# A change to a kernel

A Trainium2 kernel in raw Bass. Each change is traced through the code before it is run; then its result is given, and at the end why.

## The kernel

This version passes the check below. Parts that the changes do not touch are left out, as marked.

~~~python
import concourse.bass as bass
from concourse import mybir
from contextlib import ExitStack
F32 = mybir.dt.float32
BF16 = mybir.dt.bfloat16
ALU = mybir.AluOpType
ACT = mybir.ActivationFunctionType
AX = mybir.AxisListType
P = 128
HEADS = 16
LN_EPS = 1e-5
PARTS = 3
GH = 4
DVE_BANKS = 4
def cross_attention_moe(nc, x, ctx, Wq, Wk, Wv, Wo, Wg, ln_scale, ln_bias, W1, b1, W2, b2, out):
    B, N, D = x.shape
    L = ctx.shape[1]
    C = D // HEADS
    NB, LB = N // P, L // P
    GROUPS = HEADS // GH
    BANKS = GH * LB // 2
    KROWS = PARTS * PARTS * C
    TERM = PARTS * C
    E, H = b1.shape
    EH = E * H
    HB = EH // P
    T = B * NB
    SCALE = float(D) ** -0.5
    RING = DVE_BANKS
    LASTG = B * GROUPS
# ... lines 31 to 34 left out
    with ExitStack() as stack:
        def sb(name, shape, dt=F32):
            return stack.enter_context(nc.sbuf_tensor(name, shape, dt))
# ... lines 38 to 41 left out
        ident = sb("ident", [P, P])
        ident_bf = sb("ident_bf", [P, P], BF16)
        w_in = sb("w_in", [P, 4, D])
        w_t = sb("w_t", [P, 4, D])
        x_all = sb("x_all", [P, B, NB, D])
        x2_all = sb("x2_all", [P, B, NB, D])
        ctx_in = sb("ctx_in", [P, LB, D])
        ctx_t = sb("ctx_t", [P, L])
# ... lines 50 to 52 left out
        minus_half = sb("minus_half", [P, T])
        eps = sb("eps", [P, NB])
        zero = sb("zero", [P, 1])
        xn = sb("xn", [P, NB, D])
        xn_t = sb("xn_t", [P, N])
        kf = sb("kf", [P, L])
        qf = sb("qf", [P, N])
        k_rest = sb("k_rest", [P, L])
        q_rest = sb("q_rest", [P, N])
        k_parts = sb("k_parts", [P, PARTS, L], BF16)
        q_parts = sb("q_parts", [P, PARTS, N], BF16)
        k_stack = sb("k_stack", [P, HEADS, L], BF16)
        q_stack = sb("q_stack", [P, HEADS, N], BF16)
        v_ones = sb("v_ones", [P, LB, HEADS, C + 1])
        v_hat = sb("v_hat", [P, GROUPS, GH, LB, 32])
# ... lines 68 to 72 left out
        recip_den = sb("recip_den", [P, NB, GH])
        o_n = sb("o_n", [P, NB, D])
        o_t = sb("o_t", [P, N])
        wg_t = sb("wg_t", [P, E])
        scale_t = sb("scale_t", [P, E])
        bias_t = sb("bias_t", [P, E])
        w1_raw = sb("w1_raw", [P, E, H])
        w1_s = sb("w1_s", [P, E, H])
# ... lines 81 to 94 stand in the diff
        top = sb("top", [P, 4])
# ... lines 96 to 135 stand in the diff
            if not isinstance(value, int) or value > 0:
                eng.wait_ge(semaphore, value)
# ... lines 138 to 157 stand in the diff
            def load_ctx(b):
                sp.dma_start(ctx_in[:, :, :], ctx[b].rearrange("(k p) d -> p k d", p=P)).then_inc(ctx_loaded, 16)
            def heads_of(half):
                return slice(half * HALF, (half + 1) * HALF)
            def load_k(half):
                kd = k_parts_dram.rearrange("b (c h) l -> (b c) h l", h=HEADS)[:, heads_of(half), :]
                for a in range(PARTS):
                    sp.dma_start(k_stack[a * TERM:(a + 1) * TERM, heads_of(half), :], kd).then_inc(half_loaded[half], 16)
            def load_q(half):
                qd = q_parts_dram.rearrange("a b (c h) n -> (a b c) h n", h=HEADS)[:, heads_of(half), :]
                sp.dma_start(q_stack[0:KROWS, heads_of(half), :], qd).then_inc(half_loaded[half], 16)
            def store_k(b):
                sp.wait_ge(k_parts_ready, b + 1)
                sp.dma_start(k_parts_dram.rearrange("b p l -> p b l"), k_parts[:, :, :]).then_inc(k_stored, 16)
                sp.wait_ge(k_stored, (b + 1) * 16)
            def store_q(b):
                sp.wait_ge(q_parts_ready, b + 1)
# ... lines 175 to 182 stand in the diff
                sp.dma_start(x_all[:, b, :, :], x[b].rearrange("(s p) d -> p s d", p=P)).then_inc(x_rest_loaded, 16)
            sp.wait_ge(ctx_transposed, 1)
            load_ctx(1)
            store_k(0)
# ... lines 187 to 191 left out
            with nc.allow_non_contiguous_dma(reason="small weights"):
                sp.dma_start(wg_t[:, :], Wg.rearrange("e d -> d e")).then_inc(small_loaded, 16)
# ... lines 194 to 199 left out
            def batch(b, more):
# ... lines 201 to 203 left out
                sp.wait_ge(half1_loaded, (b + 1) * 16 * LOADS)
                store_k(b + 1)
                sp.wait_ge(scores_ready, (b * GROUPS + 2) * BANKS)
                load_k(0)
                store_q(b + 1)
                load_q(0)
                sp.wait_ge(scores_ready, (b * GROUPS + 4) * BANKS)
                load_k(1)
                load_q(1)
# ... lines 213 to 218 stand in the diff
                             y_sb[:, c % 2, :, :]).then_inc(y_stored[c % 2], 16)
            for stored in y_stored:
                sp.wait_ge(stored, 16 * (T // 8))
# ... lines 222 to 272 stand in the diff
                slot = g
                pool.tensor_tensor(
                    v_hat[:, slot, :, :, 0:C + 1],
                    v_ones[:, :, GH * g:GH * g + GH, :].rearrange("p l h c -> p h l c"),
# ... lines 277 to 328 stand in the diff
                for s in range(NB):
                    dve.bn_aggr(mean_var[:, s, :], stats[:, s, :]).then_inc(moments_ready, 1)
            def x_norm(b):
                dve.wait_ge(moments_ready, 2 * (b + 1))
                dve.wait_ge(rstd_ready, b + 1)
                need(dve, xn_transposed, b)
                for s in range(NB):
                    ins = dve.tensor_scalar(xn[:, s, :], x_all[:, b, s, :], mean_var[:, s, 0:1], rstd[:, s:s + 1],
                                            ALU.subtract, ALU.mult)
                ins.then_inc(xn_ready, 1)
            def copy_ctx_t(b):
                dve.wait_ge(ctx_transposed, b + 1)
                need(dve, v_projected, b)
                dve.tensor_copy(ctx_t[:, :], TB[:, :]).then_inc(ctx_t_ready, 1)
            def copy_k(b):
                dve.wait_ge(k_projected, b + 1)
                need(dve, k_parts_ready, b)
                dve.tensor_copy(kf[:, :], PB[:, :]).then_inc(k_copied, 1)
            def copy_xn_t(b):
                dve.wait_ge(xn_transposed, b + 1)
                need(dve, q_projected, b)
                dve.tensor_copy(xn_t[:, :], TB[:, 0:N]).then_inc(xn_t_ready, 1)
            def copy_q(b):
                dve.wait_ge(q_projected, b + 1)
                need(dve, q_parts_ready, b)
                dve.tensor_scalar(qf[:, :], PB[:, 0:N], SCALE, None, ALU.mult).then_inc(q_copied, 1)
            def copy_v(b):
                dve.wait_ge(v_projected, b + 1)
# ... lines 357 to 375 stand in the diff
                    if k == 3 and live(G - 2):
                        dve.wait_ge(pv_done, G - 1)
                        need(dve, o_transposed, G - 2)
                        dve.tensor_copy(o_sb[:, :], O[:, 0:N]).then_inc(o_copied, 1)
                    if k == 7 and live(G - 2):
                        g2 = (g - 2) % GROUPS
# ... lines 382 to 387 left out
                        dve.tensor_tensor(
                            o_n[:, :, g2 * GH * C:(g2 + 1) * GH * C].rearrange("p s (h c) -> p s h c", h=GH),
                            o_view[:, :, :, 0:C],
                            recip_den[:, :, :].unsqueeze(3).to_broadcast([P, NB, GH, C]),
                            ALU.mult).then_inc(o_normed, 1)
                    if k == 3 and live(G - 1):
                        slot = (g - 1) % GROUPS
# ... lines 395 to 417 stand in the diff
                                dve.wait_ge(o_t_transposed, b)
                                dve.tensor_copy(o_t[:, :], TB[:, 0:N]).then_inc(o_t_copied, 1)
                            if k == 5:
                                dve.wait_ge(wo_projected, b)
# ... lines 422 to 459 stand in the diff
                dve.tensor_tensor(first[:, :, :], logits[:, :, :], top[:, :].unsqueeze(2).to_broadcast([P, 4, E]),
                                  ALU.is_equal).then_inc(first_done, 1)
                dve.wait_ge(first_done, 2 * c + 1)
                dve.tensor_tensor(first[:, :, :], first[:, :, :], order[:, :].unsqueeze(1).to_broadcast([P, 4, E]),
                                  ALU.mult).then_inc(first_done, 1)
# ... lines 465 to 493 stand in the diff
                if not live(G):
                    return
                slot = g
                for k in range(BANKS):
                    act.wait_ge(max_ready, G * BANKS + k + 1)
                    for j in range(2):
                        hq, lb = k // 2, 2 * (k % 2) + j
                        i = hq * LB + lb
                        ins = act.activation(expd[:, slot, hq, lb, :], S[k % RING][:, j * N:(j + 1) * N], ACT.Exp,
                                             bias=neg_max[:, k, j:j + 1], scale=1.0,
# ... lines 504 to 538 stand in the diff
                for s in range(NB):
                    ins = transpose(TB[:, s * P:(s + 1) * P], xn[:, s, :])
                ins.then_inc(xn_transposed, 1)
            def project_q(b):
# ... lines 543 to 557 stand in the diff
                for k in range(BANKS):
                    if live(G):
                        if k == 0 and g == 0:
                            pe.wait_ge(half0_loaded, (b + 1) * 16 * LOADS)
                        if k == 0 and g == GROUPS // 2:
                            pe.wait_ge(half1_loaded, (b + 1) * 16 * LOADS)
                        need(pe, exps_done, G * BANKS + k + 1 - RING)
                        h = GH * g + k // 2
                        for j in range(2):
                            lb = 2 * (k % 2) + j
                            ins = pe.matmul(S[k % RING][:, j * N:(j + 1) * N],
                                            k_stack[0:KROWS, h, lb * P:(lb + 1) * P],
                                            q_stack[0:KROWS, h, :], start=True, stop=True)
                        ins.then_inc(scores_ready, 1)
                    if k == 5 and live(G - 2):
                        pe.wait_ge(o_copied, G - 1)
                        need(pe, o_normed, G - 2)
                        for s in range(NB):
# ... lines 576 to 592 stand in the diff
                            pe.wait_ge(o_normed, G - 2)
                            for s in range(NB):
                                ins = transpose(TB[:, s * P:(s + 1) * P], o_n[:, s, :])
                            ins.then_inc(o_t_transposed, 1)
                        if k == 4:
                            pe.wait_ge(o_t_copied, b)
                            for s in range(NB):
                                ins = pe.matmul(TB[:, s * P:(s + 1) * P], o_t[:, s * P:(s + 1) * P], w_t[:, 3, :],
                                                start=True, stop=True)
                            ins.then_inc(wo_projected, 1)
                    lag = 1 if k >= PV_FROM else 2
                    lb = k - PV_FROM + (lag - 1) * BANKS
                    if lb < LB and live(G - lag):
                        slot = (g - lag) % GROUPS
                        if lb == 0:
                            pe.wait_ge(v_hat_ready, G)
                            need(pe, o_copied, G - 1)
                        for hq in range(GH):
                            ins = pe.matmul(O[32 * hq:32 * hq + 32, 0:N], v_hat[:, slot, hq, lb, :],
                                            expd[:, slot, hq, lb, :], start=(lb == 0), stop=(lb == LB - 1),
# ... lines 613 to 673 stand in the diff
    import numpy as _np
    import concourse.bacc as _bacc
    from concourse import mybir as _mybir
# ... lines 677 to 688 left out
~~~

## The check

Each version is built for the chip and then run in the instruction-level simulator with its race detector on. The run must end, and the outputs must be finite and agree with the reference within bounds. A version can fail by a data race, a semaphore race, a deadlock, NaN or inf, wrong values, a read of memory that it has not written, or a refusal by the build. The simulator fills memory that was never written with NaN and refuses most reads of bytes that still belong to an earlier tile.

## Change 1, to the kernel above

~~~diff
--- before.py
+++ after.py
@@ -81,14 +81,14 @@
         b1_col = sb("b1_col", [P, HB])
         w2_sb = sb("w2_sb", [P, HB, D])
         b2_sb = sb("b2_sb", [E, D])
+        b2_rest = sb("b2_rest", [E, D])
+        b2_split = sb("b2_split", [E, PARTS, D], BF16)
+        b2_parts = sb("b2_parts", [PARTS * E, D], BF16)
         own = sb("own", [P, HB, E])
         ones_e = sb("ones_e", [P, HB, E])
         own_bias = sb("own_bias", [P, HB, E])
         bias_sum = sb("bias_sum", [P, HB])
         hid_bias = sb("hid_bias", [P, HB])
-        fstats = sb("fstats", [P, T, 6])
-        fmv = sb("fmv", [P, T, 2])
-        frow = sb("frow", [P, 6, T])
         xh = sb("xh", [P, 4, D])
         xh_t = sb("xh_t", [P, 2, 512])
         logits = sb("logits", [P, 4, E])
@@ -96,40 +96,44 @@
         first = sb("first", [P, 4, E])
         ftop = sb("ftop", [P, 4])
         order = sb("order", [P, E])
-        onehot = sb("onehot", [P, 4, E], BF16)
+        onehot = sb("onehot", [P, 2, 4, PARTS, E], BF16)
         hid = sb("hid", [P, 2, HB, 512])
         hid_m = sb("hid_m", [P, 2, HB, 512])
-        mask_t = sb("mask_t", [E, 2, 512])
-        mask_bf = sb("mask_bf", [E, 2, 512], BF16)
+        mask_bf = sb("mask_bf", [PARTS * E, 2, 512], BF16)
         expand = sb("expand", [E, HB, P], BF16)
+        stats2 = sb("stats2", [P, NB, 6])
+        mean_var2 = sb("mean_var2", [P, NB, 2])
+        f_tmp = sb("f_tmp", [P, 6, NB])
+        ffn_scale = sb("ffn_scale", [P, B, NB])
+        ffn_mean = sb("ffn_mean", [P, B, NB])
         y_sb = sb("y_sb", [P, 2, 4, D])
         S = [bank(f"scores{i}") for i in range(RING)]
         O = bank("o_acc")
         TB = bank("transposes")
         PB = bank("projections")
         M = bank("mixed")
-        (consts_ready, ident0, w_loaded, x0_loaded, x_rest_loaded, ctx_loaded, small_loaded, w_transposed,
+        (consts_ready, ident_ready, filled, v_filled, ffn_consts, stats2_done, moments2_ready, w_loaded, x0_loaded, x_rest_loaded, ctx_loaded, small_loaded, w_transposed,
          w_ready, stats_done, moments_ready, eps_added, rstd_ready, xn_ready, xn_transposed, xn_t_ready,
          ctx_transposed, ctx_t_ready, k_projected, k_copied, q_projected, q_copied, v_projected, v_copied,
          k_split, q_split, k_parts_ready, q_parts_ready, k_stored, q_stored, half0_loaded, half1_loaded,
          scores_ready, max_ready, exps_done, recip_ready, v_hat_ready, pv_done, o_copied, o_transposed,
          den_ready, o_normed, o_t_transposed, o_t_copied, wo_projected, x2_ready) = [
             sem(n) for n in (
-                "consts_ready ident0 w_loaded x0_loaded x_rest_loaded ctx_loaded small_loaded w_transposed "
+                "consts_ready ident_ready filled v_filled ffn_consts stats2_done moments2_ready w_loaded x0_loaded x_rest_loaded ctx_loaded small_loaded w_transposed "
                 "w_ready stats_done moments_ready eps_added rstd_ready xn_ready xn_transposed xn_t_ready "
                 "ctx_transposed ctx_t_ready k_projected k_copied q_projected q_copied v_projected v_copied "
                 "k_split q_split k_parts_ready q_parts_ready k_stored q_stored half0_loaded half1_loaded "
                 "scores_ready max_ready exps_done recip_ready v_hat_ready pv_done o_copied o_transposed "
                 "den_ready o_normed o_t_transposed o_t_copied wo_projected x2_ready").split()]
-        (f_stats, f_moments, f_small, xh_ready, xh_transposed, xh_t_ready, hid_projected, gelu_done,
+        (f_small, xh_ready, xh_transposed, xh_t_ready, hid_projected, gelu_done,
          logits_projected, logits_copied, top_done, first_done, ftop_done, onehot_ready, masks_projected, mask_t_ready,
          hid_masked, y_projected, y_ready, y_stored0, y_stored1, w1_scaled, bias_projected, bias_masked, bias_summed,
-         hid_bias_ready) = [
+         hid_bias_ready, b2_stage, b2_split_ready, b2_parts_loaded) = [
             sem(n) for n in (
-                "f_stats f_moments f_small xh_ready xh_transposed xh_t_ready hid_projected gelu_done "
+                "f_small xh_ready xh_transposed xh_t_ready hid_projected gelu_done "
                 "logits_projected logits_copied top_done first_done ftop_done onehot_ready masks_projected mask_t_ready "
                 "hid_masked y_projected y_ready y_stored0 y_stored1 w1_scaled bias_projected bias_masked bias_summed "
-                "hid_bias_ready").split()]
+                "hid_bias_ready b2_stage b2_split_ready b2_parts_loaded").split()]
         half_loaded = (half0_loaded, half1_loaded)
         y_stored = (y_stored0, y_stored1)
         def need(eng, semaphore, value):
@@ -138,20 +142,45 @@
         AHEAD = 3
         PV_FROM = 6
         LOOPS = B - 2
-        def schedule(eng, step):
+        SMALL = 8
+        def schedule(eng, step, before=None):
             for G in range(AHEAD):
+                if G == 2 and before is not None:
+                    before()
                 step(G, 0, G)
             with eng.Fori(0, LOOPS) as r:
                 for i in range(AHEAD, AHEAD + GROUPS):
                     step(r * GROUPS + i, r + i // GROUPS, i % GROUPS)
-            for G in range(LOOPS * GROUPS + AHEAD, LASTG + AHEAD):
+            for G in range(LOOPS * GROUPS + AHEAD, LASTG):
                 step(G, G // GROUPS, G % GROUPS)
+        def finish_with(front, back, eng, step):
+            step(LASTG, B, 0)
+            front(0)
+            step(LASTG + 1, B, 1)
+            front(1)
+            step(LASTG + 2, B, 2)
+            back(0)
+            for c in range(2, T // 4):
+                front(c)
+                back(c - 1)
+            back(T // 4 - 1)
         def stages_next(G):
             return not isinstance(G, int) or G // GROUPS + 1 < B
+        def norms_ahead(G):
+            return not isinstance(G, int) or G // GROUPS + 2 < B
         def finishes(G):
             return not isinstance(G, int) or G >= GROUPS
         def live(G):
             return not isinstance(G, int) or 0 <= G < LASTG
+        def split(eng, full, rest, parts, stage_done, ready, b):
+            zeros = zero[0:full.shape[0], :].to_broadcast([full.shape[0], full.shape[1]])
+            eng.tensor_tensor(parts[:, 0, :], full[:, :], zeros, ALU.add).then_inc(stage_done, 1)
+            eng.wait_ge(stage_done, 3 * b + 1)
+            eng.tensor_tensor(rest[:, :], full[:, :], parts[:, 0, :], ALU.subtract).then_inc(stage_done, 1)
+            eng.wait_ge(stage_done, 3 * b + 2)
+            eng.tensor_tensor(parts[:, 1, :], rest[:, :], zeros, ALU.add).then_inc(stage_done, 1)
+            eng.wait_ge(stage_done, 3 * b + 3)
+            eng.tensor_tensor(parts[:, 2, :], rest[:, :], parts[:, 1, :], ALU.subtract).then_inc(ready, 1)
         block = stack.enter_context(nc.Block())
         @block.sync
         def _(sp):
@@ -175,8 +204,8 @@
                 for t in range(PARTS):
                     sp.dma_start(q_parts_dram[:, t].rearrange("a p n -> p a n"), q_parts[:, :, :]).then_inc(q_stored, 16)
                 sp.wait_ge(q_stored, (b + 1) * 16 * PARTS)
+            load_ctx(0)
             sp.dma_start(x_all[:, 0, :, :], x[0].rearrange("(s p) d -> p s d", p=P)).then_inc(x0_loaded, 16)
-            load_ctx(0)
             for i, w in enumerate((Wq, Wk, Wv, Wo)):
                 sp.dma_start(w_in[:, i, :], w).then_inc(w_loaded, 16)
             for b in range(1, B):
@@ -213,6 +242,9 @@
             with sp.Fori(0, B - 2) as b:
                 batch(b, True)
             batch(B - 2, False)
+            sp.wait_ge(b2_split_ready, 1)
+            for a in range(PARTS):
+                sp.dma_start(b2_parts[a * E:(a + 1) * E, :], b2_split[:, a, :]).then_inc(b2_parts_loaded, 16)
             for c in range(T // 4):
                 sp.wait_ge(y_ready, c + 1)
                 sp.dma_start(out[2 * c:2 * c + 2].rearrange("b (s p) d -> p (b s) d", p=P),
@@ -222,51 +254,29 @@
         @block.gpsimd
         def _(pool):
             for m in (ident, ident_bf):
-                pool.memset(m[:, :], 0.0).then_inc(ident0, 1)
-            pool.memset(own[:, :, :], 1.0).then_inc(ident0, 1)
-            pool.memset(expand[:, :, :], 1.0).then_inc(ident0, 1)
+                pool.memset(m[:, :], 0.0).then_inc(filled, 1)
+            pool.wait_ge(filled, 2)
+            for m in (ident, ident_bf):
+                pool.affine_select(out=m[:, :], in_=m[:, :], compare_op=ALU.not_equal, fill=1.0, base=0,
+                                   pattern=[[-1, P]], channel_multiplier=1).then_inc(ident_ready, 1)
             pool.memset(minus_half[:, :], -0.5).then_inc(consts_ready, 1)
             pool.memset(eps[:, :], LN_EPS).then_inc(consts_ready, 1)
             pool.memset(zero[:, :], 0.0).then_inc(consts_ready, 1)
-            pool.memset(v_hat[:, :, :, :, :], 0.0).then_inc(consts_ready, 1)
-            pool.memset(v_ones[:, :, :, :], 1.0).then_inc(consts_ready, 1)
-            for e in range(E):
-                pool.memset(order[:, e:e + 1], float(E - e)).then_inc(consts_ready, 1)
-            pool.wait_ge(ident0, 4)
-            for m in (ident, ident_bf):
-                pool.affine_select(out=m[:, :], in_=m[:, :], compare_op=ALU.not_equal, fill=1.0, base=0,
-                                   pattern=[[-1, P]], channel_multiplier=1).then_inc(consts_ready, 1)
-            pool.affine_select(out=own[:, :, :], in_=own[:, :, :], compare_op=ALU.is_ge, fill=0.0, base=0,
-                               pattern=[[P, HB], [-H, E]], channel_multiplier=1).then_inc(ident0, 1)
-            pool.affine_select(out=expand[:, :, :], in_=expand[:, :, :], compare_op=ALU.is_ge, fill=0.0, base=0,
-                               pattern=[[P, HB], [1, P]], channel_multiplier=-H).then_inc(ident0, 1)
-            pool.wait_ge(ident0, 6)
-            pool.affine_select(out=expand[:, :, :], in_=expand[:, :, :], compare_op=ALU.is_ge, fill=0.0, base=H - 1,
-                               pattern=[[-P, HB], [-1, P]], channel_multiplier=H).then_inc(consts_ready, 1)
-            pool.affine_select(out=own[:, :, :], in_=own[:, :, :], compare_op=ALU.is_ge, fill=0.0, base=H - 1,
-                               pattern=[[-P, HB], [H, E]], channel_multiplier=-1).then_inc(consts_ready, 1)
+            pool.wait_ge(consts_ready, 3)
             def make_rstd(b):
                 pool.wait_ge(moments_ready, 2 * (b + 1))
                 need(pool, xn_ready, b)
                 pool.tensor_tensor(rstd[:, :], mean_var[:, :, 1], eps[:, :], ALU.add).then_inc(eps_added, 1)
                 pool.wait_ge(eps_added, b + 1)
                 pool.tensor_tensor(rstd[:, :], rstd[:, :], minus_half[:, 0:NB], ALU.pow).then_inc(rstd_ready, 1)
-            def split(full, rest, parts, split_sem, ready, stored, stores, b):
-                need(pool, stored, 16 * stores * b)
-                zeros = zero[:, :].to_broadcast([P, full.shape[1]])
-                pool.tensor_tensor(parts[:, 0, :], full[:, :], zeros, ALU.add).then_inc(split_sem, 1)
-                pool.wait_ge(split_sem, 3 * b + 1)
-                pool.tensor_tensor(rest[:, :], full[:, :], parts[:, 0, :], ALU.subtract).then_inc(split_sem, 1)
-                pool.wait_ge(split_sem, 3 * b + 2)
-                pool.tensor_tensor(parts[:, 1, :], rest[:, :], zeros, ALU.add).then_inc(split_sem, 1)
-                pool.wait_ge(split_sem, 3 * b + 3)
-                pool.tensor_tensor(parts[:, 2, :], rest[:, :], parts[:, 1, :], ALU.subtract).then_inc(ready, 1)
             def split_k(b):
                 pool.wait_ge(k_copied, b + 1)
-                split(kf, k_rest, k_parts, k_split, k_parts_ready, k_stored, 1, b)
+                need(pool, k_stored, 16 * b)
+                split(pool, kf, k_rest, k_parts, k_split, k_parts_ready, b)
             def split_q(b):
                 pool.wait_ge(q_copied, b + 1)
-                split(qf, q_rest, q_parts, q_split, q_parts_ready, q_stored, PARTS, b)
+                need(pool, q_stored, 16 * PARTS * b)
+                split(pool, qf, q_rest, q_parts, q_split, q_parts_ready, b)
             def make_v_hat(G, b, g):
                 pool.wait_ge(recip_ready, G + 1)
                 pool.wait_ge(v_copied, b + 1)
@@ -277,52 +287,71 @@
                     recip_sum[:, slot, :].rearrange("p (h l) -> p h l", h=GH).unsqueeze(3)
                     .to_broadcast([P, GH, LB, C + 1]),
                     ALU.mult).then_inc(v_hat_ready, 1)
-            pool.wait_ge(consts_ready, 9 + E)
             make_rstd(0)
-            split_k(0)
+            pool.memset(v_ones[:, :, :, :], 1.0).then_inc(v_filled, 1)
             split_q(0)
+            make_rstd(1)
+            pool.memset(v_hat[:, :, :, :, :], 0.0).then_inc(v_filled, 1)
+            for e in range(E):
+                pool.memset(order[:, e:e + 1], float(E - e)).then_inc(ffn_consts, 1)
+            pool.memset(own[:, :, :], 1.0).then_inc(filled, 1)
+            pool.memset(expand[:, :, :], 1.0).then_inc(filled, 1)
+            pool.wait_ge(filled, 4)
+            pool.affine_select(out=own[:, :, :], in_=own[:, :, :], compare_op=ALU.is_ge, fill=0.0, base=0,
+                               pattern=[[P, HB], [-H, E]], channel_multiplier=1).then_inc(filled, 1)
+            pool.affine_select(out=expand[:, :, :], in_=expand[:, :, :], compare_op=ALU.is_ge, fill=0.0, base=0,
+                               pattern=[[P, HB], [1, P]], channel_multiplier=-H).then_inc(filled, 1)
+            pool.wait_ge(filled, 6)
+            pool.affine_select(out=own[:, :, :], in_=own[:, :, :], compare_op=ALU.is_ge, fill=0.0, base=H - 1,
+                               pattern=[[-P, HB], [H, E]], channel_multiplier=-1).then_inc(ffn_consts, 1)
+            pool.affine_select(out=expand[:, :, :], in_=expand[:, :, :], compare_op=ALU.is_ge, fill=0.0, base=H - 1,
+                               pattern=[[-P, HB], [-1, P]], channel_multiplier=H).then_inc(ffn_consts, 1)
+            pool.wait_ge(v_filled, 2)
+            def ffn_norm(b):
+                mean, var = mean_var2[:, :, 0], mean_var2[:, :, 1]
+                pool.wait_ge(moments2_ready, 2 * (b + 1))
+                half = minus_half[:, 0:NB]
+                done = b * SMALL
+                def chained(out, in0, in1, op):
+                    nonlocal done
+                    done = done + 1
+                    pool.tensor_tensor(out, in0, in1, op).then_inc(f_small, 1)
+                    pool.wait_ge(f_small, done)
+                zeros = zero[:, :].to_broadcast([P, NB])
+                chained(f_tmp[:, 0, :], var, eps[:, :], ALU.add)
+                chained(f_tmp[:, 1, :], f_tmp[:, 0, :], half, ALU.pow)
+                chained(f_tmp[:, 2, :], f_tmp[:, 1, :], f_tmp[:, 1, :], ALU.mult)
+                chained(f_tmp[:, 3, :], f_tmp[:, 2, :], var, ALU.mult)
+                chained(f_tmp[:, 4, :], f_tmp[:, 3, :], eps[:, :], ALU.add)
+                chained(f_tmp[:, 5, :], f_tmp[:, 4, :], half, ALU.pow)
+                chained(ffn_scale[:, b, :], f_tmp[:, 5, :], f_tmp[:, 1, :], ALU.mult)
+                chained(ffn_mean[:, b, :], mean, zeros, ALU.add)
             def step(G, b, g):
                 if live(G - 1):
                     make_v_hat(G - 1, b - 1 if g == 0 else b, (g - 1) % GROUPS)
-                if stages_next(G):
-                    if g == 0:
-                        make_rstd(b + 1)
-                    if g == 1:
-                        split_k(b + 1)
-                    if g == 2:
+                if g == 1 and stages_next(G):
+                    split_k(b + 1)
+                if g == 2:
+                    if stages_next(G):
                         split_q(b + 1)
-            schedule(pool, step)
-            mean, var = fmv[:, :, 0], fmv[:, :, 1]
-            pool.wait_ge(f_moments, T)
-            done = 0
-            def chained(ins):
-                nonlocal done
-                done += 1
-                ins.then_inc(f_small, 1)
-                pool.wait_ge(f_small, done)
-            chained(pool.tensor_scalar(frow[:, 0, :], var, LN_EPS, None, ALU.add))
-            chained(pool.tensor_tensor(frow[:, 1, :], frow[:, 0, :], minus_half[:, :], ALU.pow))
-            chained(pool.tensor_tensor(frow[:, 2, :], frow[:, 1, :], frow[:, 1, :], ALU.mult))
-            chained(pool.tensor_tensor(frow[:, 3, :], frow[:, 2, :], var, ALU.mult))
-            chained(pool.tensor_scalar(frow[:, 4, :], frow[:, 3, :], LN_EPS, None, ALU.add))
-            chained(pool.tensor_tensor(frow[:, 5, :], frow[:, 4, :], minus_half[:, :], ALU.pow))
-            chained(pool.tensor_tensor(frow[:, 0, :], frow[:, 5, :], frow[:, 1, :], ALU.mult))
+                    if finishes(G):
+                        ffn_norm(b - 1)
+                if g == 3 and norms_ahead(G):
+                    make_rstd(b + 2)
+            def split_b2():
+                pool.wait_ge(small_loaded, 7 * 16)
+                split(pool, b2_sb, b2_rest, b2_split, b2_stage, b2_split_ready, 0)
+            schedule(pool, step, split_b2)
+            for G in range(LASTG, LASTG + AHEAD):
+                step(G, B, G % GROUPS)
         @block.vector
         def _(dve):
-            for i in range(4):
-                dve.wait_ge(w_transposed, 4)
-                src = M[:, i * D:(i + 1) * D]
-                dst = w_t[:, i, :]
-                if i < 2:
-                    src = src.rearrange("p (h c) -> p h c", h=HEADS)
-                    dst = dst.rearrange("p (c h) -> p h c", h=HEADS)
-                dve.tensor_copy(dst, src).then_inc(w_ready, 1)
             def x_stats(b):
                 if isinstance(b, int) and b == 0:
                     dve.wait_ge(x0_loaded, 16)
                 else:
                     dve.wait_ge(x_rest_loaded, 16 * (B - 1))
-                    dve.wait_ge(rstd_ready, b)
+                    dve.wait_ge(xn_ready, b)
                 for s in range(NB):
                     dve.bn_stats(stats[:, s, :], x_all[:, b, s, :]).then_inc(stats_done, 1)
             def x_moments():
@@ -357,19 +386,38 @@
                 need(dve, v_hat_ready, b * GROUPS)
                 dve.tensor_copy(v_ones[:, :, :, 0:C],
                                 PB[:, :].rearrange("p (l h c) -> p l h c", l=LB, h=HEADS)).then_inc(v_copied, 1)
+            copy_ctx_t(0)
+            for i in range(4):
+                dve.wait_ge(w_transposed, 4)
+                src = M[:, i * D:(i + 1) * D]
+                dst = w_t[:, i, :]
+                if i < 2:
+                    src = src.rearrange("p (h c) -> p h c", h=HEADS)
+                    dst = dst.rearrange("p (c h) -> p h c", h=HEADS)
+                dve.tensor_copy(dst, src).then_inc(w_ready, 1)
             x_stats(0)
             dve.wait_ge(stats_done, NB)
             x_moments()
+            copy_k(0)
+            dve.wait_ge(consts_ready, 3)
             x_norm(0)
-            copy_ctx_t(0)
-            copy_k(0)
+            dve.wait_ge(k_copied, 1)
+            split(dve, kf, k_rest, k_parts, k_split, k_parts_ready, 0)
             copy_xn_t(0)
             copy_q(0)
+            x_stats(1)
+            dve.wait_ge(stats_done, 2 * NB)
+            x_moments()
+            x_norm(1)
             def step(G, b, g):
                 for k in range(BANKS):
                     if live(G):
-                        if g == 0 and k == 2 and stages_next(G):
-                            dve.wait_ge(stats_done, (b + 2) * NB)
+                        if g == 3 and k == 3 and norms_ahead(G):
+                            dve.wait_ge(stats_done, (b + 3) * NB)
+                        if g == 2 and k == 6 and finishes(G):
+                            dve.wait_ge(x2_ready, b)
+                        if g == 2 and k == 7 and finishes(G):
+                            dve.wait_ge(stats2_done, b * NB)
                         dve.wait_ge(scores_ready, G * BANKS + k + 1)
                         dve.tensor_reduce(neg_max[:, k, :], S[k % RING][:, :].rearrange("p (j n) -> p j n", j=2),
                                           AX.X, ALU.max, negate=True).then_inc(max_ready, 1)
@@ -395,23 +443,23 @@
                         dve.wait_ge(exps_done, G * BANKS)
                         dve.reciprocal(recip_sum[:, slot, :], row_sum[:, slot, :]).then_inc(recip_ready, 1)
                     if g == 0 and live(G):
-                        if k == 1 and stages_next(G):
-                            x_stats(b + 1)
-                        if k == 2 and stages_next(G):
-                            x_moments()
                         if k == 4:
                             copy_v(b)
-                        if stages_next(G):
-                            if k == 5:
-                                copy_ctx_t(b + 1)
-                            if k == 6:
-                                x_norm(b + 1)
+                        if stages_next(G) and k == 6:
+                            copy_ctx_t(b + 1)
+                    if g == 3 and live(G) and norms_ahead(G):
+                        if k == 1:
+                            x_stats(b + 2)
+                        if k == 4:
+                            x_moments()
+                        if k == 6:
+                            x_norm(b + 2)
                     if g == 1 and stages_next(G):
-                        if k == 0:
+                        if k == 2:
                             copy_k(b + 1)
-                        if k == 2:
+                        if k == 4:
                             copy_xn_t(b + 1)
-                        if k == 6:
+                        if k == 7:
                             copy_q(b + 1)
                     if g == 2 and finishes(G):
                             if k == 2:
@@ -422,38 +470,39 @@
                                 dve.tensor_tensor(x2_all[:, b - 1, :, :], x_all[:, b - 1, :, :],
                                                   TB[:, 0:N].rearrange("p (s d) -> p s d", s=NB),
                                                   ALU.add).then_inc(x2_ready, 1)
-            schedule(dve, step)
-            dve.wait_ge(small_loaded, 7 * 16)
-            dve.tensor_tensor(w1_s[:, :, :], w1_raw[:, :, :], scale_t[:, :].unsqueeze(2).to_broadcast([P, E, H]),
-                              ALU.mult).then_inc(w1_scaled, 1)
-            dve.wait_ge(bias_projected, 1)
-            dve.tensor_tensor(own_bias[:, :, :], own[:, :, :],
-                              PB[:, 0:HB * E].rearrange("p (a e) -> p a e", a=HB), ALU.mult).then_inc(bias_masked, 1)
-            dve.wait_ge(bias_masked, 1)
-            dve.tensor_reduce(bias_sum[:, :], own_bias[:, :, :], AX.X, ALU.add).then_inc(bias_summed, 1)
-            dve.wait_ge(bias_summed, 1)
-            dve.tensor_tensor(hid_bias[:, :], bias_sum[:, :], b1_col[:, :], ALU.add).then_inc(hid_bias_ready, 1)
+                            if k == 6:
+                                if not live(G):
+                                    dve.wait_ge(x2_ready, b)
+                                for s in range(NB):
+                                    dve.bn_stats(stats2[:, s, :], x2_all[:, b - 1, s, :]).then_inc(stats2_done, 1)
+                            if k == 7:
+                                if not live(G):
+                                    dve.wait_ge(stats2_done, b * NB)
+                                for s in range(NB):
+                                    dve.bn_aggr(mean_var2[:, s, :], stats2[:, s, :]).then_inc(moments2_ready, 1)
+            def ffn_weights():
+                dve.wait_ge(small_loaded, 7 * 16)
+                dve.wait_ge(ffn_consts, E + 2)
+                dve.tensor_tensor(w1_s[:, :, :], w1_raw[:, :, :], scale_t[:, :].unsqueeze(2).to_broadcast([P, E, H]),
+                                  ALU.mult).then_inc(w1_scaled, 1)
+                dve.wait_ge(bias_projected, 1)
+                dve.tensor_tensor(own_bias[:, :, :], own[:, :, :],
+                                  M[:, 0:HB * E].rearrange("p (a e) -> p a e", a=HB), ALU.mult).then_inc(bias_masked, 1)
+                dve.wait_ge(bias_masked, 1)
+                dve.tensor_reduce(bias_sum[:, :], own_bias[:, :, :], AX.X, ALU.add).then_inc(bias_summed, 1)
+                dve.wait_ge(bias_summed, 1)
+                dve.tensor_tensor(hid_bias[:, :], bias_sum[:, :], b1_col[:, :], ALU.add).then_inc(hid_bias_ready, 1)
             x2_tiles = x2_all[:, :, :, :].rearrange("p b s d -> p (b s) d")
-            dve.wait_ge(x2_ready, B)
-            for t in range(T):
-                dve.bn_stats(fstats[:, t, :], x2_tiles[:, t, :]).then_inc(f_stats, 1)
-            for t in range(T):
-                dve.wait_ge(f_stats, t + 1)
-                dve.bn_aggr(fmv[:, t, :], fstats[:, t, :]).then_inc(f_moments, 1)
-            dve.wait_ge(f_moments, T)
-            dve.wait_ge(f_small, 7)
-            def norm_tiles(c):
+            def front(c):
+                dve.wait_ge(f_small, SMALL * 2 * (c + 1))
                 need(dve, xh_transposed, c)
                 for s in range(4):
                     t = 4 * c + s
-                    ins = dve.tensor_scalar(xh[:, s, :], x2_tiles[:, t, :], fmv[:, t, 0:1], frow[:, 0, t:t + 1],
-                                            ALU.subtract, ALU.mult)
+                    ins = dve.tensor_scalar(xh[:, s, :], x2_tiles[:, t, :], ffn_mean[:, t // NB, t % NB:t % NB + 1],
+                                            ffn_scale[:, t // NB, t % NB:t % NB + 1], ALU.subtract, ALU.mult)
                 ins.then_inc(xh_ready, 1)
-                dve.wait_ge(xh_transposed, c + 1)
-                dve.tensor_copy(xh_t[:, c % 2, :], TB[:, :]).then_inc(xh_t_ready, 1)
-            def route(c):
                 dve.wait_ge(logits_projected, c + 1)
-                dve.tensor_copy(logits[:, :, :], M[:, 0:4 * E].rearrange("p (s e) -> p s e", s=4)).then_inc(logits_copied, 1)
+                dve.tensor_copy(logits[:, :, :], S[2][:, 0:4 * E].rearrange("p (s e) -> p s e", s=4)).then_inc(logits_copied, 1)
                 dve.wait_ge(logits_copied, c + 1)
                 dve.tensor_reduce(top[:, :], logits[:, :, :], AX.X, ALU.max).then_inc(top_done, 1)
                 dve.wait_ge(top_done, c + 1)
@@ -465,29 +514,23 @@
                 dve.wait_ge(first_done, 2 * c + 2)
                 dve.tensor_reduce(ftop[:, :], first[:, :, :], AX.X, ALU.max).then_inc(ftop_done, 1)
                 dve.wait_ge(ftop_done, c + 1)
-                need(dve, masks_projected, 3 * c - 2)
-                dve.tensor_tensor(onehot[:, :, :], first[:, :, :], ftop[:, :].unsqueeze(2).to_broadcast([P, 4, E]),
+                need(dve, masks_projected, 3 * c - 5)
+                dve.tensor_tensor(onehot[:, c % 2, :, :, :],
+                                  first[:, :, :].unsqueeze(2).to_broadcast([P, 4, PARTS, E]),
+                                  ftop[:, :].unsqueeze(2).unsqueeze(3).to_broadcast([P, 4, PARTS, E]),
                                   ALU.is_equal).then_inc(onehot_ready, 1)
-            def mask_hidden(c):
+            def back(c):
                 for a in range(HB):
                     dve.wait_ge(masks_projected, 3 * c + a + 2)
                     dve.wait_ge(gelu_done, 2 * c + a + 1)
                     dve.tensor_tensor(hid_m[:, c % 2, a, :], hid[:, c % 2, a, :], (S[2], S[3])[a][:, :],
                                       ALU.mult).then_inc(hid_masked, 1)
-            def finish(c):
                 dve.wait_ge(y_projected, c + 1)
                 need(dve, y_stored[c % 2], 16 * (c // 2))
                 dve.tensor_tensor(y_sb[:, c % 2, :, :], x2_tiles[:, 4 * c:4 * c + 4, :],
                                   PB[:, :].rearrange("p (s d) -> p s d", s=4), ALU.add).then_inc(y_ready, 1)
-            norm_tiles(0)
-            route(0)
-            for c in range(T // 4):
-                if c + 1 < T // 4:
-                    norm_tiles(c + 1)
-                mask_hidden(c)
-                if c + 1 < T // 4:
-                    route(c + 1)
-                finish(c)
+            schedule(dve, step, ffn_weights)
+            finish_with(front, back, dve, step)
         @block.scalar
         def _(act):
             def step(G, b, g):
@@ -504,35 +547,42 @@
                                              accum_out=row_sum[:, slot, i:i + 1])
                     ins.then_inc(exps_done, 1)
             schedule(act, step)
-            act.wait_ge(hid_bias_ready, 1)
-            for c in range(T // 4):
+            def front(c):
+                act.wait_ge(xh_transposed, c + 1)
+                need(act, hid_projected, 2 * (c - 1))
+                act.activation(xh_t[:, c % 2, :], TB[:, :], ACT.Copy).then_inc(xh_t_ready, 1)
                 need(act, hid_masked, 2 * (c - 1))
-                act.wait_ge(masks_projected, 3 * c + 1)
-                need(act, y_projected, c - 1)
-                act.activation(mask_bf[:, c % 2, :], O[0:E, :], ACT.Copy).then_inc(mask_t_ready, 1)
-                act.activation(mask_t[:, c % 2, :], O[0:E, :], ACT.Copy).then_inc(mask_t_ready, 1)
+                act.wait_ge(hid_bias_ready, 1)
                 for a in range(HB):
                     act.wait_ge(hid_projected, 2 * c + a + 1)
                     act.activation(hid[:, c % 2, a, :], S[a][:, :], ACT.Gelu, bias=hid_bias[:, a:a + 1],
                                    scale=1.0).then_inc(gelu_done, 1)
+            def back(c):
+                act.wait_ge(masks_projected, 3 * c + 1)
+                need(act, y_projected, c - 1)
+                act.activation(mask_bf[:, c % 2, :], S[3][0:PARTS * E, :], ACT.Copy).then_inc(mask_t_ready, 1)
+            finish_with(front, back, act, step)
         @block.tensor
         def _(pe):
             def transpose(o, i):
                 return pe.transpose(o, i, ident[:, :])
-            pe.wait_ge(consts_ready, 9 + E)
-            for i in range(4):
+            def transpose_weights():
                 pe.wait_ge(w_loaded, 16 * 4)
-                transpose(M[:, i * D:(i + 1) * D], w_in[:, i, :]).then_inc(w_transposed, 1)
+                for i in range(4):
+                    transpose(M[:, i * D:(i + 1) * D], w_in[:, i, :]).then_inc(w_transposed, 1)
             def transpose_ctx(b):
                 pe.wait_ge(ctx_loaded, 16 * (b + 1))
                 need(pe, xn_t_ready, b)
                 for k in range(LB):
                     ins = transpose(TB[:, k * P:(k + 1) * P], ctx_in[:, k, :])
                 ins.then_inc(ctx_transposed, 1)
-            def project_k(b):
+            def project_k(b, half):
                 pe.wait_ge(ctx_t_ready, b + 1)
                 need(pe, v_copied, b)
-                pe.matmul(PB[:, :], w_t[:, 1, :], ctx_t[:, :], start=True, stop=True).then_inc(k_projected, 1)
+                cols = slice(half * L // 2, (half + 1) * L // 2)
+                ins = pe.matmul(PB[:, cols], w_t[:, 1, :], ctx_t[:, cols], start=True, stop=True)
+                if half == 1:
+                    ins.then_inc(k_projected, 1)
             def transpose_xn(b):
                 pe.wait_ge(xn_ready, b + 1)
                 pe.wait_ge(ctx_t_ready, b + 1)
@@ -543,15 +593,19 @@
                 pe.wait_ge(xn_t_ready, b + 1)
                 pe.wait_ge(k_copied, b + 1)
                 pe.matmul(PB[:, 0:N], w_t[:, 0, :], xn_t[:, :], start=True, stop=True).then_inc(q_projected, 1)
-            def project_v(b):
+            def project_v(b, half):
                 pe.wait_ge(q_copied, b + 1)
-                for k in range(LB):
+                for k in range(half * LB // 2, (half + 1) * LB // 2):
                     ins = pe.matmul(PB[:, k * P:(k + 1) * P], ctx_t[:, k * P:(k + 1) * P], w_t[:, 2, :],
                                     start=True, stop=True)
-                ins.then_inc(v_projected, 1)
+                if half == 1:
+                    ins.then_inc(v_projected, 1)
+            pe.wait_ge(ident_ready, 2)
             transpose_ctx(0)
+            transpose_weights()
             pe.wait_ge(w_ready, 4)
-            project_k(0)
+            project_k(0, 0)
+            project_k(0, 1)
             transpose_xn(0)
             project_q(0)
             def step(G, b, g):
@@ -576,17 +630,19 @@
                             ins = transpose(M[:, s * P:(s + 1) * P], o_sb[:, s * P:(s + 1) * P])
                         ins.then_inc(o_transposed, 1)
                     if g == 0 and live(G):
-                        if k == 1:
-                            project_v(b)
+                        if k in (2, 3):
+                            project_v(b, k - 2)
                         if stages_next(G):
-                            if k == 3:
+                            if k == 4:
                                 transpose_ctx(b + 1)
-                            if k == 6:
-                                project_k(b + 1)
                     if g == 1 and stages_next(G):
                         if k == 0:
+                            project_k(b + 1, 0)
+                        if k == 1:
+                            project_k(b + 1, 1)
+                        if k == 3:
                             transpose_xn(b + 1)
-                        if k == 4:
+                        if k == 5:
                             project_q(b + 1)
                     if g == 2 and finishes(G):
                         if k == 1:
@@ -613,61 +669,61 @@
                                             tile_position=(0, 32 * hq))
                         if lb == LB - 1:
                             ins.then_inc(pv_done, 1)
-            schedule(pe, step)
-            pe.wait_ge(small_loaded, 7 * 16)
-            for a in range(HB):
-                ins = pe.matmul(PB[:, a * E:(a + 1) * E],
-                                w1_raw[:, a * (E // HB):(a + 1) * (E // HB), :].rearrange("p e h -> p (e h)"),
-                                bias_t[:, :], start=True, stop=True)
-            ins.then_inc(bias_projected, 1)
-            pe.wait_ge(bias_masked, 1)
-            pe.wait_ge(w1_scaled, 1)
-            pe.wait_ge(x2_ready, B)
-            pe.wait_ge(exps_done, LASTG * BANKS)
-            pe.wait_ge(o_copied, LASTG)
-            def hidden(c):
+            def ffn_weights():
+                pe.wait_ge(small_loaded, 7 * 16)
+                for a in range(HB):
+                    ins = pe.matmul(M[:, a * E:(a + 1) * E],
+                                    w1_raw[:, a * (E // HB):(a + 1) * (E // HB), :].rearrange("p e h -> p (e h)"),
+                                    bias_t[:, :], start=True, stop=True)
+                ins.then_inc(bias_projected, 1)
+                pe.wait_ge(bias_masked, 1)
+            def front(c):
+                if c == 0:
+                    pe.wait_ge(exps_done, LASTG * BANKS)
+                    pe.wait_ge(w1_scaled, 1)
                 pe.wait_ge(xh_ready, c + 1)
                 need(pe, xh_t_ready, c)
+                if c > 2:
+                    pe.wait_ge(x2_ready, B)
                 for s in range(4):
                     ins = transpose(TB[:, s * P:(s + 1) * P], xh[:, s, :])
                 ins.then_inc(xh_transposed, 1)
                 pe.wait_ge(xh_t_ready, c + 1)
-                need(pe, logits_copied, c)
+                need(pe, hid_masked, 2 * (c - 1))
                 for s in range(4):
-                    ins = pe.matmul(M[:, s * E:(s + 1) * E], xh_t[:, c % 2, s * P:(s + 1) * P], wg_t[:, :],
+                    ins = pe.matmul(S[2][:, s * E:(s + 1) * E], xh_t[:, c % 2, s * P:(s + 1) * P], wg_t[:, :],
                                     start=True, stop=True)
                 ins.then_inc(logits_projected, 1)
                 need(pe, gelu_done, 2 * c)
                 for a in range(HB):
                     w1_a = w1_s[:, a * (E // HB):(a + 1) * (E // HB), :].rearrange("p e h -> p (e h)")
                     pe.matmul(S[a][:, :], w1_a, xh_t[:, c % 2, :], start=True, stop=True).then_inc(hid_projected, 1)
-            def masks(c):
+            def back(c):
                 pe.wait_ge(onehot_ready, c + 1)
                 need(pe, hid_masked, 2 * c)
-                need(pe, mask_t_ready, 2 * c)
                 for s in range(4):
-                    ins = pe.matmul(O[0:E, s * P:(s + 1) * P], onehot[:, s, :], ident_bf[:, :], start=True, stop=True)
+                    ins = pe.matmul(S[3][0:PARTS * E, s * P:(s + 1) * P], onehot[:, c % 2, s, :, :].rearrange("p a e -> p (a e)"), ident_bf[:, :],
+                                    start=True, stop=True)
                 ins.then_inc(masks_projected, 1)
-                pe.wait_ge(mask_t_ready, 2 * c + 1)
+                pe.wait_ge(mask_t_ready, c + 1)
+                if c + 1 < T // 4:
+                    pe.wait_ge(logits_copied, c + 2)
                 for a in range(HB):
-                    pe.matmul((S[2], S[3])[a][:, :], expand[:, a, :], mask_bf[:, c % 2, :],
+                    pe.matmul((S[2], S[3])[a][:, :], expand[0:E, a, :], mask_bf[0:E, c % 2, :],
                               start=True, stop=True).then_inc(masks_projected, 1)
-            def down(c):
-                pe.wait_ge(hid_masked, 2 * (c + 1))
-                pe.wait_ge(mask_t_ready, 2 * (c + 1))
                 need(pe, y_ready, c)
+                pe.wait_ge(b2_parts_loaded, 16 * PARTS)
+                for a in range(HB):
+                    pe.wait_ge(hid_masked, 2 * c + a + 1)
                 for s in range(4):
                     o = PB[:, s * D:(s + 1) * D]
                     for a in range(HB):
                         pe.matmul(o, hid_m[:, c % 2, a, s * P:(s + 1) * P], w2_sb[:, a, :], start=(a == 0), stop=False)
-                    ins = pe.matmul(o, mask_t[:, c % 2, s * P:(s + 1) * P], b2_sb[:, :], start=False, stop=True)
+                    ins = pe.matmul(o, mask_bf[0:PARTS * E, c % 2, s * P:(s + 1) * P], b2_parts[0:PARTS * E, :],
+                                    start=False, stop=True)
                 ins.then_inc(y_projected, 1)
-            hidden(0)
-            for c in range(T // 4):
-                masks(c)
-                if c + 1 < T // 4:
-                    hidden(c + 1)
-                down(c)
+            schedule(pe, step, ffn_weights)
+            finish_with(front, back, pe, step)
 _INS = ["x", "ctx_1024", "L0_xattn_Wq", "L0_xattn_Wk", "L0_xattn_Wv", "L0_xattn_Wo", "L0_ffn_Wg",
         "L0_ffn_ln_scale", "L0_ffn_ln_bias", "L0_ffn_W1", "L0_ffn_b1", "L0_ffn_W2", "L0_ffn_b2"]
 def kernel(**inputs):
~~~

### Trace

1. Hunks in order.
   - Buffers: b2_rest, b2_split, b2_parts, stats2, mean_var2, f_tmp, ffn_scale, ffn_mean added; fstats, fmv, frow, mask_t dropped; onehot gains two slots and PARTS copies; mask_bf has PARTS*E rows.
   - Semaphores: ident_ready, filled, v_filled, ffn_consts, stats2_done, moments2_ready and three b2 ones added; ident0, f_stats and f_moments dropped.
   - Schedule: a `before` hook ahead of G=2; `finish_with` interleaves the last three steps with FFN fronts and backs; `split` is shared.
   - SP: load_ctx(0) first; b2_parts loads before the stores.
   - Pool: constants reordered, make_rstd two batches ahead, per-batch ffn_norm, split_b2.
   - DVE: prelude reordered, k split of batch 0, x norm moved to g=3, stats2 at g=2, front/back.
   - ACT: copies TB to xh_t, one mask copy from S[3].
   - PE: projections split in halves, bias product in M, logits in S[2], masks in S[3].

2. Shapes. TB (512 columns) fills ctx_t, so L=512 and LB=4; two N fill a bank, so N=256, NB=2, BANKS=8, GROUPS=4. `(S[2], S[3])[a]` gives HB=2. B is not printed; `if c > 2` fits B=8, T=16, four chunks. mask_t alone frees 4 KiB per partition and the additions are small, so space does not grow.

3. Do the constants reach their readers? PE waits `ident_ready, 2` before any transpose. DVE waits `consts_ready, 3` before reading zero. own, expand and order give ffn_consts E+2, which DVE waits for; PE reads expand only after w1_scaled, which follows that wait. v_ones is filled after make_rstd(0) and v_filled is waited for only by Pool. Can copy_v(0) overtake the fill? DVE first passes rstd_ready 2 in x_norm(1), from a later Pool instruction. The Trainium skill describes GpSimd as FIFO, each core finishing its share of one instruction before the next, with completion needing all eight cores. A later completion therefore covers the fill. Pool's own use follows `wait_ge(v_filled, 2)`.

4. Batch 0 prelude. DVE: copy_ctx_t, weights, stats, copy_k, x_norm, split, copy_xn_t, copy_q, then batch 1 norm. PE: ctx transpose, weight transposes, project_k, transpose_xn, project_q. Each wait names something earlier in the other list. Pool make_rstd(1) follows split_q(0), which needs q_copied 1, issued before x_stats(1). No cycle.

5. k_split is raised by DVE to 3 and later by Pool. Can Pool's wait for 4 mix with DVE's? Pool's split_k(1) waits k_copied 2 and k_stored 16, both after DVE waited for 3 and raised k_parts_ready to 1. The phases are ordered, and k_parts and k_rest with them.

6. Lookahead bounds. Loop r covers i=3..6. At i=3, b=r and x_stats(b+2) reaches at most batch B-1 at r=B-3. The tail's g=3 at G=4B-5 has b=B-2, so norms_ahead is false. Norms 0 and 1 come from the prelude and 2..B-1 from the loop: each once. x_stats(b) waits xn_ready b, protecting stats and mean_var; stats_done `(b+3)*NB` is waited for at k=3, before x_moments at k=4.

7. Halved projections. Two start=True products share PB. The Trainium skill's PSUM page says the start flag clears bits, not data, so the first half survives. project_v runs at k=2,3 and copy_v at k=4; project_k at next k=0,1 needs v_copied; copy_k at k=2. transpose_xn k=3, copy_xn_t k=4, project_q k=5, copy_q k=7. DVE's k never needs a later PE k, so no cycle.

8. The hook before G=2. PE writes M, whose weight transposes were consumed (w_ready 4). M's next write is k=5 of G=2, after bias_masked. DVE waits bias_projected, and finishing its step 1 needs only PE's step 1. Small loads are partly left out, but the old 7*16 count stands.

9. ffn_norm: eight chained operations match SMALL=8; batch b ends at 8(b+1). front(c) waits 16(c+1), two batches, four tiles. front(1) needs batches 0–3, front(2) 0–5, and front(3) comes after Pool's last ffn_norm. Can DVE overwrite mean_var2 while Pool reads? For each next batch, Pool's following make_v_hat comes after ffn_norm's last self-wait; v_hat_ready leads to pv_done, which DVE waits for before its next g=2. For the final one, step LASTG+1 waits pv_done LASTG. Closed. x2_ready b and stats2_done b*NB precede their reads, live or not.

10. Finish order: step, front 0, step, front 1, step, back 0, front 2, back 1, and so on, alike on DVE, ACT and PE. PE step LASTG needs v_hat_ready LASTG, from recip at DVE k=3 of the same step. PE front(0) waits all exps, freeing S. TB: front(1) waits xh_t_ready 2 before step LASTG+2 writes TB. Does front(2) have to wait for x2's read of TB, given the wait is only for c>2? xh_ready 3 comes from DVE after its own `wait_ge(x2_ready, b)` at k=6, so yes, it is ordered.

11. S[2] and S[3]. Logits c need hid_masked 2(c-1), the products of chunk c-2. Expansion c waits logits_copied c+2, so chunk c+1's logits were taken. At c=1 nothing waits explicitly for logits 0, but xh_ready 2 follows DVE's wait on logits_copied 1. Masks wait hid_masked 2c; expansion into S[3] waits mask_t_ready c+1. S[0], S[1] are guarded by gelu_done 2c.

12. Slots. onehot at c=2 waits masks_projected 1, chunk 0's mask product. mask_bf waits y_projected c-1; xh_t waits hid_projected 2(c-1); hid waits hid_masked 2(c-1); hid_m follows DVE's y_projected wait in the previous back. PB's first y product follows copy_v through xh_ready.

13. Operands. onehot's broadcasts have three free dims, as v_hat's. Mask rows (a e) match b2_parts rows a*E+e, so three bf16 parts sum to b2; bf16 and fp32 products both accumulate fp32 in PSUM. SP loads b2_parts before waiting on y_ready, so PE's wait for 48 ends.

14. The riskiest new access is the reuse of TB and S[2] across interleaved fronts and steps; xh_ready after `dve.wait_ge(x2_ready, b)` and `pe.wait_ge(logits_copied, c + 2)` close it. No fault remains in the printed lines; the residue is the unprinted SP lines and B. The forecast is a pass.

Verdict before the run: it passes the check (chance of passing: 86 in 100).

### Result

The version passed the check.

## Why change 1 passed

A near version failed with a data race:

~~~text
RaceCondition: Single-core race (core 0)
READ(kf) without proper synchronization with prior op WRITE(kf) which is DVE instruction #10, but this READ is only synchronized with DVE instructions through #9.
Prior Instruction I-448 : DVE TensorCopy wait:S[k_projected]>=1 out=[dt.float32@kf_set:[[512, 128], [1, 512]]] in=[dt.float32@projections_set:[[512, 128], [1, 512]]]  update:S[k_copied]++1
Current Instruction I-454 : DVE TensorTensor out=[dt.bfloat16@k_parts_set:[[1536, 128], [1, 512]]] in=[dt.float32@kf_set:[[512, 128], [1, 512]], dt.float32@zero_set:[[1, 128], [0, 512]]] op=AluOpType.add  update:S[k_split]++1
Prior Instruction Traceback:
  File
~~~

From that version to this one:

~~~diff
--- before.py
+++ after.py
@@ -402,4 +402,5 @@
             dve.wait_ge(consts_ready, 3)
             x_norm(0)
+            dve.wait_ge(k_copied, 1)
             split(dve, kf, k_rest, k_parts, k_split, k_parts_ready, 0)
             copy_xn_t(0)
@@ -551,8 +552,4 @@
                 need(act, hid_projected, 2 * (c - 1))
                 act.activation(xh_t[:, c % 2, :], TB[:, :], ACT.Copy).then_inc(xh_t_ready, 1)
-            def back(c):
-                act.wait_ge(masks_projected, 3 * c + 1)
-                need(act, y_projected, c - 1)
-                act.activation(mask_bf[:, c % 2, :], S[3][0:PARTS * E, :], ACT.Copy).then_inc(mask_t_ready, 1)
                 need(act, hid_masked, 2 * (c - 1))
                 act.wait_ge(hid_bias_ready, 1)
@@ -561,4 +558,8 @@
                     act.activation(hid[:, c % 2, a, :], S[a][:, :], ACT.Gelu, bias=hid_bias[:, a:a + 1],
                                    scale=1.0).then_inc(gelu_done, 1)
+            def back(c):
+                act.wait_ge(masks_projected, 3 * c + 1)
+                need(act, y_projected, c - 1)
+                act.activation(mask_bf[:, c % 2, :], S[3][0:PARTS * E, :], ACT.Copy).then_inc(mask_t_ready, 1)
             finish_with(front, back, act, step)
         @block.tensor
~~~

The easiest place to break is the moved split of batch 0. `copy_k(0)` writes `kf` on DVE and raises `k_copied`; DVE itself then reads `kf` in the first operation of `split`. The line that orders the pair is `dve.wait_ge(k_copied, 1)`, standing after `x_norm(0)`.

The near version lacks that line, and its message names the pair: the TensorCopy into `kf`, DVE instruction #10, and the TensorTensor that reads `kf`, synchronized only through #9. The count agrees: one context copy, four weight copies, two `bn_stats` and two `bn_aggr` make nine, and `x_norm(0)` waits for those through `moments_ready`. Nothing on DVE waited for the tenth before `split` read it. The second hunk, which moves ACT's Gelu from `back` to `front`, has no part in this message; it removes a separate cycle, since PE's `front(1)` needs `gelu_done` 2 before PE reaches the masks that ACT's `back(0)` waits for.

In the kernel before the change Pool did this split, and `pool.wait_ge(k_copied, b + 1)` in `split_k` ordered the read across engines. The move to DVE left that wait behind, so it had to be written again.

The rule comes from the message, and the Trainium skill's VectorE page agrees that a same-engine read-after-write needs a semaphore. That page also measured that one intervening DVE operation removed the stale read, and `x_norm(0)` puts two between; what the near version would do on a chip was not run.

The trace in hindsight. The forecast was right, but no step tested the place that matters. Step 4 lists "copy_k, x_norm, split" and looks only for a cycle; step 5 orders `k_split` between DVE and Pool, not the read of `kf`. The reasons given elsewhere close other risks.

Step 4 is false in "Each wait names something earlier in the other list": `k_copied` and `stats_done` are raised by DVE itself, and `rstd_ready` by Pool. Step 8 is false in "needs only PE's step 1": at G=1 DVE also runs `dve.wait_ge(exps_done, G * BANKS)`, 8 increments from ACT, and `copy_q(1)` needs Pool's `q_parts_ready` 1.

Step 2 guessed B=8, and step 8 rested on left-out loads for the 7*16 count. The pass settles that the count is reached, not the value of B.

To carry over. When work moves to the engine that produced its input, check that the wait which ordered it across engines is written again, since program order on DVE does not by itself order a read after a write there.
